# A change to a kernel

A Trainium2 kernel in raw Bass. Each change is traced through the code before it is run; then its result is given, and at the end why.

## The inputs

From the reference program:

~~~python
kernel_name = 'mk_dlrm_tower_d1_rec_r8_851d7a'
~~~

The reference program's inputs, by name, type and shape:

~~~text
dense_ctx: float32 [2048, 16]
ids: int32 [2048, 40]
tbl_0: float32 [1000, 64]
tbl_1: float32 [12500, 64]
tbl_2: float32 [1250, 64]
tbl_3: float32 [1250, 64]
tbl_4: float32 [125000, 64]
tbl_5: float32 [12500, 64]
tbl_6: float32 [12500, 64]
tbl_7: float32 [1000, 64]
tbl_8: float32 [125000, 64]
tbl_9: float32 [12500, 64]
tbl_10: float32 [1000, 64]
tbl_11: float32 [1000, 64]
tbl_12: float32 [1000, 64]
tbl_13: float32 [125000, 64]
tbl_14: float32 [1000, 64]
tbl_15: float32 [1250, 64]
tbl_16: float32 [1250, 64]
tbl_17: float32 [12500, 64]
tbl_18: float32 [1000, 64]
tbl_19: float32 [1250, 64]
tbl_20: float32 [1000, 64]
tbl_21: float32 [1000, 64]
tbl_22: float32 [1250, 64]
tbl_23: float32 [12500, 64]
tbl_24: float32 [1250, 64]
tbl_25: float32 [12500, 64]
tbl_26: float32 [12500, 64]
tbl_27: float32 [1000, 64]
tbl_28: float32 [1250, 64]
tbl_29: float32 [1000, 64]
tbl_30: float32 [1000, 64]
tbl_31: float32 [1000, 64]
tbl_32: float32 [1000, 64]
tbl_33: float32 [1000, 64]
tbl_34: float32 [1000, 64]
tbl_35: float32 [1000, 64]
tbl_36: float32 [1000, 64]
tbl_37: float32 [1000, 64]
tbl_38: float32 [1000, 64]
tbl_39: float32 [1000, 64]
W_top1: float32 [796, 512]
b_top1: float32 [512]
W_top2: float32 [512, 256]
b_top2: float32 [256]
W_top3: float32 [256, 1]
L0_rec_param: float32 [64, 780, 64]
~~~

## The kernel

This version passes the check below.

~~~python
from contextlib import ExitStack
from itertools import product
import concourse.bass as bass
import numpy as np
from concourse import mybir
F32 = mybir.dt.float32
I32 = mybir.dt.int32
ALU = mybir.AluOpType
ACT = mybir.ActivationFunctionType
AX = mybir.AxisListType
P = 128
FIELDS = 40
E = 64
B = 2048
CH = 512
NCH = B // CH
BT = CH // P
DENSE = 16
H1, H2 = 512, 256
DUOS = FIELDS // 2
KEPT = 4
ROWS = 2 * KEPT
BATCH = 4
FIELD_UNITS = []
for _m in range(1, DUOS):
    FIELD_UNITS += [("full", _m, _k) for _k in range(KEPT if _m >= KEPT else 0, _m)]
    if _m % 2:
        FIELD_UNITS.append(("diag", _m - 1, _m))
NF = len(FIELD_UNITS) // BATCH
NS = DUOS - KEPT
BATCHES = []
for _j in range(NF):
    BATCHES.append(("fields", _j))
    if _j % 2 and _j // 2 < NS:
        BATCHES.append(("samples", KEPT + _j // 2))
NB = len(BATCHES)
NU = BATCH * NB
AT = {x: n for n, x in enumerate(BATCHES)}
assert NU == 200 and NF * BATCH == len(FIELD_UNITS)
QUADS = BATCH // 2
SLOTS = 16
GROUP_BATCHES = SLOTS // QUADS
FGROUPS = -(-NF // GROUP_BATCHES)
SGROUPS = NS * 2 * ROWS // P
PER_GROUP = NS // SGROUPS
GROUPS = [("fields", 0), ("fields", 1), ("samples", 0), ("fields", 2), ("fields", 3), ("samples", 1), ("fields", 4)]
NG = len(GROUPS)
GROUP_NO = {x: n for n, x in enumerate(GROUPS)}
assert NG == FGROUPS + SGROUPS and SGROUPS * PER_GROUP == NS
DENSE_ROW = 2 * (NF * QUADS - (FGROUPS - 1) * SLOTS)
assert DENSE_ROW + DENSE <= 32
RING = 3
PROD = 2 * BATCH
DPROD = 3
RAW = 4
STAGE = 4
ZS = 10
TURN = 10
FLIGHT = 4
FIRST = {0: 0}
LAST = {}
for _b, (_kind, _x) in enumerate(BATCHES):
    for _i in range(BATCH):
        _u = BATCH * _b + _i
        _used = FIELD_UNITS[BATCH * _x + _i][1:] if _kind == "fields" else (_x,)
        for _d in _used:
            LAST[_d] = _u
        for _d in range(max(_used) + 1):
            FIRST.setdefault(_d, _u)
AUX_AT = {}
DUO_AT = {}
_at = 0
for _c in range(NCH):
    for _d in range(DUOS):
        _at = min(_at + TURN, NU * _c + FIRST[_d])
        DUO_AT[_c, _d] = _at
        AUX_AT.setdefault(_at, []).append(("duo", _c, _d))
for _c in range(NCH):
    AUX_AT.setdefault(NU * _c + BATCH * (AT["samples", 11] + 3), []).append(("turn", _c, 0))
for _c in range(NCH - 1):
    AUX_AT.setdefault(NU * (_c + 1) + BATCH, []).append(("turn", _c, 1))
    for _m, _x in zip(range(5, 19, 2), [("h1", _c, 0), ("h1", _c, 1), ("h1", _c, 2), ("h1", _c, 3), ("h2", _c, 0), ("h2", _c, 1), ("y", _c, 0)]):
        AUX_AT.setdefault(NU * (_c + 1) + BATCH * AT["samples", _m] + 3, []).append(_x)
AUX = [x for at in sorted(AUX_AT) for x in AUX_AT[at]]
AUX_NO = {x: n for n, x in enumerate(AUX)}
PLACE = {}
FREED = {}
_until = []
for _c in range(NCH):
    for _d in range(0, DUOS, 2):
        _free = [n for n, last in enumerate(_until) if last + RING + 1 < DUO_AT[_c, _d]]
        _n = _free[0] if _free else len(_until)
        FREED[_c, _d] = _until[_n] if _free else None
        _until[_n : _n + 1] = [NU * _c + max(LAST[_d], LAST[_d + 1])]
        PLACE[_c, _d], PLACE[_c, _d + 1] = 2 * _n, 2 * _n + 1
PLACES = 2 * len(_until)
def pair_index(r, c):
    return r * (2 * FIELDS - 1 - r) // 2 + c - r - 1
def fm_mlp_kernel(nc, dense_t, ids_t, tables, param_b, W1g, b1t, W2t, b2t, W3t, out):
    out_v = out.rearrange("(a n) o -> a (n o)", n=CH)
    with ExitStack() as ctx:
        def sb(name, shape, dt=F32):
            return ctx.enter_context(nc.sbuf_tensor(name, shape, dt))
        def sem(name):
            return ctx.enter_context(nc.semaphore(name))
        ident = sb("ident", [P, P])
        sel = sb("sel", [P, 62])
        idx = sb("idx", [P, NCH, FIELDS, BT], I32)
        kept = sb("kept", [P, 2, BT, KEPT * P])
        stage = sb("stage", [P, STAGE, BT, P])
        emb = sb("emb", [P, PLACES, CH])
        raw = sb("raw", [P, RAW, BATCH * P])
        prod = sb("prod", [P, PROD, 2, CH])
        act_prod = sb("act_prod", [P, BT, 2, CH])
        dve_prod = sb("dve_prod", [P, DPROD, 2, CH])
        sums = sb("sums", [P, BT, NS * 2 * ROWS])
        z = sb("z", [P, ZS, CH])
        W1 = sb("W1", [P, NG, H1])
        W2 = sb("W2", [P, H1 // P, H2])
        W3 = sb("W3", [P, H2 // P])
        b1 = sb("b1", [P, H1 // P])
        b2 = sb("b2", [P, H2 // P])
        h1 = sb("h1", [P, H1 // P, CH])
        h2 = sb("h2", [P, H2 // P, CH])
        y_out = sb("y_out", [1, CH])
        ring = ctx.enter_context(nc.psum_tensor("ring", [P, RING, 2, CH], F32))
        z_ps = ctx.enter_context(nc.psum_tensor("z_ps", [P, CH], F32))
        aux = ctx.enter_context(nc.psum_tensor("aux", [P, CH], F32))
        first_idx_loaded = sem("first_idx_loaded")
        idx_loaded = sem("idx_loaded")
        consts_loaded = sem("consts_loaded")
        consts_made = sem("consts_made")
        ident_zero = sem("ident_zero")
        sel_zero = sem("sel_zero")
        pool_waited = sem("pool_waited")
        kept_gathered = [[sem(f"kept_gathered{i}_{j}") for j in range(KEPT)] for i in range(2)]
        stage_gathered = [sem(f"stage_gathered{i}") for i in range(STAGE)]
        raw_loaded = [sem(f"raw_loaded{i}") for i in range(RAW)]
        unit_ready = sem("unit_ready")
        prod_done = sem("prod_done")
        act_reduced = sem("act_reduced")
        dve_reduced = sem("dve_reduced")
        group_summed = sem("group_summed")
        z_saved = sem("z_saved")
        dense_loaded = sem("dense_loaded")
        aux_ready = sem("aux_ready")
        aux_saved = sem("aux_saved")
        tail_ready = sem("tail_ready")
        tail_saved = sem("tail_saved")
        stored = sem("stored")
        def staged(c, d):
            if d < KEPT:
                return kept[:, c % 2, :, P * d : P * d + P], kept_gathered[c % 2][d], c // 2
            n = NS * c + d - KEPT
            return stage[:, n % STAGE, :, :], stage_gathered[n % STAGE], n // STAGE
        def z_place(c, kind, g):
            return (NG * c + GROUP_NO[kind, g]) % ZS
        def z_tenant(c, kind, g):
            return (NG * c + GROUP_NO[kind, g] - ZS) // NG
        def sampled(c, m, t):
            return BT * (NS * c + m - KEPT - m % 2) // 2 + t
        def sums_of(m):
            return slice(2 * ROWS * (m - KEPT), 2 * ROWS * (m - KEPT + 1))
        block = ctx.enter_context(nc.Block())
        @block.sync
        def _(sp):
            def load_weights(n):
                if n >= RAW:
                    sp.wait_ge(unit_ready, BATCH * (n - RAW + 1))
                sp.dma_start(raw[:, n % RAW, :], param_b[n % NB]).then_inc(raw_loaded[n % RAW], 16)
            def load_dense(c):
                sp.wait_ge(z_saved, FGROUPS * (c + 1))
                sp.dma_start(
                    z[DENSE_ROW : DENSE_ROW + DENSE, z_place(c, "fields", FGROUPS - 1), :],
                    dense_t[:, CH * c : CH * c + CH],
                ).then_inc(dense_loaded, 16)
            sp.dma_start(idx[:, 0, :, :], ids_t[:, 0, :, :]).then_inc(first_idx_loaded, 16)
            for n in range(2):
                load_weights(n)
            sp.dma_start(idx[:, 1:, :, :], ids_t[:, 1:, :, :]).then_inc(idx_loaded, 16)
            for n in range(2, RAW):
                load_weights(n)
            sp.dma_start(b1[:], b1t).then_inc(consts_loaded, 16)
            sp.dma_start(b2[:], b2t).then_inc(consts_loaded, 16)
            sp.dma_start(W3[:], W3t).then_inc(consts_loaded, 16)
            sp.dma_start(W1[:], W1g).then_inc(consts_loaded, 16)
            sp.dma_start(W2[:], W2t).then_inc(consts_loaded, 16)
            for n in range(RAW, NCH * NB):
                load_weights(n)
                if n >= NB and n % NB == RAW + 1:
                    load_dense(n // NB - 1)
            load_dense(NCH - 1)
        @block.gpsimd
        def _(pool):
            pool.memset(ident[:], 0.0).then_inc(ident_zero, 1)
            pool.wait_ge(ident_zero, 1)
            pool.affine_select(
                out=ident[:], in_=ident[:], compare_op=ALU.not_equal, fill=1.0, base=0, pattern=[[-1, P]],
                channel_multiplier=1,
            ).then_inc(consts_made, 1)
            pool.wait_ge(first_idx_loaded, 16)
            pool.sem_inc(pool_waited, 1)
            for n in range(NCH * DUOS):
                c, d = divmod(n, DUOS)
                to, landed, times = staged(c, d)
                if n == DUOS:
                    pool.wait_ge(idx_loaded, 16)
                if d < KEPT:
                    if c >= 2:
                        pool.wait_ge(prod_done, NU * (c - 2) + BATCH * (AT["samples", DUOS - 1] + 1))
                else:
                    at = NS * c + d - KEPT - STAGE
                    if at >= 0:
                        pool.wait_ge(aux_ready, AUX_NO["duo", at // NS, at % NS + KEPT] + 1)
                if n:
                    _, landed_last, times_last = staged((n - 1) // DUOS, (n - 1) % DUOS)
                    pool.wait_ge(landed_last, 16 * 2 * BT * (times_last + 1))
                    pool.sem_inc(pool_waited, 1)
                for i, (f, t) in enumerate(product((2 * d, 2 * d + 1), range(BT))):
                    if i == FLIGHT:
                        pool.wait_ge(landed, 16 * (2 * BT * times + FLIGHT))
                        pool.sem_inc(pool_waited, 1)
                    pool.indirect_dma_start(
                        to[:, t, E * (f % 2) : E * (f % 2) + E], None, tables[f],
                        bass.IndirectOffsetOnAxis(ap=idx[:, c, f, t : t + 1], axis=0),
                    ).then_inc(landed, 16)
        @block.scalar
        def _(act):
            def save_aux(kind, c, n):
                act.wait_ge(aux_ready, AUX_NO[kind, c, n] + 1)
                if kind == "duo":
                    if n % 2 == 0 and FREED[c, n] is not None:
                        act.wait_ge(prod_done, FREED[c, n] + 1)
                    act.activation(emb[:, PLACE[c, n], :], aux[:], ACT.Copy).then_inc(aux_saved, 1)
                elif kind == "turn":
                    if z_tenant(c, "samples", n) >= 0:
                        act.wait_ge(aux_ready, AUX_NO["h1", z_tenant(c, "samples", n), H1 // P - 1] + 1)
                    act.activation(z[:, z_place(c, "samples", n), :], aux[:], ACT.Copy).then_inc(aux_saved, 1)
                elif kind == "h1":
                    if (c, n) == (0, 0):
                        act.wait_ge(consts_loaded, 16 * 5)
                    act.activation(h1[:, n, :], aux[:], ACT.Relu, bias=b1[:, n : n + 1]).then_inc(aux_saved, 1)
                elif kind == "h2":
                    act.activation(h2[:, n, :], aux[:], ACT.Relu, bias=b2[:, n : n + 1]).then_inc(aux_saved, 1)
                else:
                    if c:
                        act.wait_ge(stored, 16 * c)
                    act.activation(y_out[:], aux[0:1, :], ACT.Copy).then_inc(aux_saved, 1)
                    act.wait_ge(aux_saved, AUX_NO[kind, c, n] + 1)
                    act.dma_start(out_v[c : c + 1, :], y_out[:]).then_inc(stored, 16)
            def save_z(c, g):
                act.wait_ge(group_summed, FGROUPS * c + g + 1)
                if z_tenant(c, "fields", g) >= 0:
                    act.wait_ge(aux_ready, AUX_NO["h1", z_tenant(c, "fields", g), H1 // P - 1] + 1)
                act.activation(z[:, z_place(c, "fields", g), :], z_ps[:], ACT.Copy).then_inc(z_saved, 1)
            def reduce(c, m, t):
                if c and t == 0 and (m - KEPT) % PER_GROUP == 0:
                    act.wait_ge(aux_ready, AUX_NO["turn", c - 1, (m - KEPT) // PER_GROUP] + 1)
                act.wait_ge(prod_done, NU * c + BATCH * AT["samples", m] + t + 1)
                for j in range(2 * ROWS):
                    part = act_prod[:, t, j // ROWS, E * (j % ROWS) : E * (j % ROWS) + E]
                    at = sums_of(m).start + j
                    op = act.activation(part, part, ACT.Copy, accum_out=sums[:, t, at : at + 1])
                op.then_inc(act_reduced, 1)
            for n in range(NCH * NB):
                for t in range(BT):
                    c, b = divmod(n - 1 - t, NB)
                    if c >= 0 and BATCHES[b][0] == "samples" and BATCHES[b][1] % 2 == 0:
                        reduce(c, BATCHES[b][1], t)
                for u in range(BATCH * n, BATCH * n + BATCH):
                    for kind, c, i in AUX_AT.get(u, ()):
                        save_aux(kind, c, i)
                c, b = divmod(n - 1, NB)
                if c >= 0 and BATCHES[b][0] == "fields":
                    j = BATCHES[b][1]
                    if j % GROUP_BATCHES == GROUP_BATCHES - 1 or j == NF - 1:
                        save_z(c, j // GROUP_BATCHES)
            last = NCH - 1
            save_z(last, FGROUPS - 1)
            act.wait_ge(tail_ready, 1)
            act.activation(z[:, z_place(last, "samples", 1), :], aux[:], ACT.Copy).then_inc(tail_saved, 1)
            for m in range(H1 // P):
                act.wait_ge(tail_ready, 1 + m + 1)
                act.activation(h1[:, m, :], ring[:, m // 2, m % 2, :], ACT.Relu, bias=b1[:, m : m + 1]).then_inc(
                    tail_saved, 1
                )
            for m in range(H2 // P):
                act.wait_ge(tail_ready, 1 + H1 // P + m + 1)
                act.activation(h2[:, m, :], ring[:, 2, m, :], ACT.Relu, bias=b2[:, m : m + 1]).then_inc(tail_saved, 1)
            act.wait_ge(tail_ready, 1 + H1 // P + H2 // P + 1)
            act.wait_ge(stored, 16 * last)
            act.activation(y_out[:], aux[0:1, :], ACT.Copy).then_inc(tail_saved, 1)
            act.wait_ge(tail_saved, 1 + H1 // P + H2 // P + 1)
            act.dma_start(out_v[last : last + 1, :], y_out[:]).then_inc(stored, 16)
            act.wait_ge(stored, 16 * NCH)
        @block.vector
        def _(dve):
            def reduce(c, m, t):
                if c and t == 0 and (m - KEPT) % PER_GROUP == 1:
                    dve.wait_ge(aux_ready, AUX_NO["turn", c - 1, (m - KEPT) // PER_GROUP] + 1)
                dve.wait_ge(prod_done, NU * c + BATCH * AT["samples", m] + t + 1)
                dve.tensor_reduce(
                    sums[:, t, sums_of(m)], dve_prod[:, sampled(c, m, t) % DPROD, :, :].rearrange("p a (j e) -> p (a j) e", e=E), AX.X,
                    ALU.add,
                ).then_inc(dve_reduced, 1)
            dve.memset(sel[:], 0.0).then_inc(sel_zero, 1)
            dve.wait_ge(sel_zero, 1)
            dve.memset(sel[0:E, 30:31], 1.0).then_inc(consts_made, 1)
            dve.memset(sel[E:P, 31:32], 1.0).then_inc(consts_made, 1)
            unreduced = None
            for n in range(NCH * NU):
                c, u = divmod(n, NU)
                kind, x = BATCHES[u // BATCH]
                t = u % BATCH
                dve.wait_ge(unit_ready, n + 1)
                if kind == "fields":
                    shape, m, k = FIELD_UNITS[BATCH * x + t]
                    if shape == "full":
                        by = emb[:, PLACE[c, k] : PLACE[c, k] + 1, :].to_broadcast([P, 2, CH])
                    else:
                        by = emb[:, PLACE[c, m] : PLACE[c, m] + 2, :]
                    to = prod[:, (BATCH * (NF * c + x) + t) % PROD, :, :]
                else:
                    by = kept[:, c % 2, t : t + 1, :].to_broadcast([P, 2, CH])
                    made = sampled(c, x, t)
                    if x % 2 == 0:
                        if made >= BT:
                            dve.wait_ge(act_reduced, made - BT + 1)
                        to = act_prod[:, t, :, :]
                    else:
                        if made >= DPROD:
                            dve.wait_ge(dve_reduced, made - DPROD + 1)
                        to = dve_prod[:, made % DPROD, :, :]
                dve.tensor_tensor(to, ring[:, n % RING, :, :], by, ALU.mult).then_inc(prod_done, 1)
                if unreduced:
                    reduce(*unreduced)
                unreduced = (c, x, t) if kind == "samples" and x % 2 else None
        @block.tensor
        def _(pe):
            pe.wait_ge(consts_made, 3)
            def layer1(to, c, m, groups):
                for g in groups:
                    mm = pe.matmul(
                        to, W1[:, g, P * m : P * m + P], z[:, (NG * c + g) % ZS, :], start=(g == 0), stop=(g == NG - 1)
                    )
                return mm
            def layer2(to, m, groups):
                for g in groups:
                    mm = pe.matmul(
                        to, W2[:, g, P * m : P * m + P], h1[:, g, :], start=(g == 0), stop=(g == H1 // P - 1)
                    )
                return mm
            def layer3(to):
                for g in range(H2 // P):
                    mm = pe.matmul(to, W3[:, g : g + 1], h2[:, g, :], start=(g == 0), stop=(g == H2 // P - 1))
                return mm
            def turn_sums(c, g):
                pe.wait_ge(act_reduced, BT * (NS * c + PER_GROUP * (g + 1)) // 2)
                pe.wait_ge(dve_reduced, BT * (NS * c + PER_GROUP * (g + 1)) // 2)
                for t in range(BT):
                    mm = pe.transpose(aux[:, P * t : P * t + P], sums[:, t, P * g : P * g + P], ident[:])
                return mm
            def spare_bank(kind, c, n):
                no = AUX_NO[kind, c, n]
                if no:
                    pe.wait_ge(aux_saved, no)
                if kind == "duo":
                    source, landed, times = staged(c, n)
                    pe.wait_ge(landed, 16 * 2 * BT * (times + 1))
                    for t in range(BT):
                        mm = pe.transpose(aux[:, P * t : P * t + P], source[:, t, :], ident[:])
                elif kind == "turn":
                    mm = turn_sums(c, n)
                elif kind == "h1":
                    if n == 0:
                        pe.wait_ge(consts_loaded, 16 * 5)
                        pe.wait_ge(dense_loaded, 16 * (c + 1))
                    mm = layer1(aux[:], c, n, range(NG))
                elif kind == "h2":
                    mm = layer2(aux[:], n, range(H1 // P))
                else:
                    mm = layer3(aux[0:1, :])
                mm.then_inc(aux_ready, 1)
            def make_unit(n):
                c, u = divmod(n, NU)
                kind, x = BATCHES[u // BATCH]
                t = u % BATCH
                at = n // BATCH
                if t == 0:
                    pe.wait_ge(raw_loaded[at % RAW], 16 * (at // RAW + 1))
                newest = max([d for d in range(DUOS) if FIRST[d] == u], default=0)
                if newest:
                    pe.wait_ge(aux_saved, AUX_NO["duo", c, newest] + 1)
                if n >= RING:
                    pe.wait_ge(prod_done, n - RING + 1)
                if kind == "fields":
                    shape, m, k = FIELD_UNITS[BATCH * x + t]
                    odd = m if shape == "full" else k
                    w = raw[:, at % RAW, P * t : P * t + P]
                    pe.matmul(ring[:, n % RING, 0, :], w[0:E], emb[0:E, PLACE[c, m], :], start=True, stop=True)
                    pe.matmul(
                        ring[:, n % RING, 1, :], w[E:P], emb[E:P, PLACE[c, odd], :], start=True, stop=True
                    ).then_inc(unit_ready, 1)
                else:
                    columns = emb[:, PLACE[c, x], P * t : P * t + P]
                    pe.matmul(ring[:, n % RING, 0, :], columns[0:E], raw[0:E, at % RAW, :], start=True, stop=True)
                    pe.matmul(
                        ring[:, n % RING, 1, :], columns[E:P], raw[E:P, at % RAW, :], start=True, stop=True
                    ).then_inc(unit_ready, 1)
            def sum_batch(c, j):
                pe.wait_ge(prod_done, NU * c + BATCH * (AT["fields", j] + 1))
                g = j // GROUP_BATCHES
                if j % GROUP_BATCHES == 0 and c + g:
                    pe.wait_ge(z_saved, FGROUPS * c + g)
                for i in range(QUADS):
                    slot = (QUADS * j + i) % SLOTS
                    for q in range(4):
                        mm = pe.matmul(
                            z_ps[32 * q : 32 * q + 32, :], sel[:, 30 - 2 * slot : 62 - 2 * slot],
                            prod[:, (BATCH * (NF * c + j) + 2 * i + q // 2) % PROD, q % 2, :],
                            start=(slot == 0), stop=(slot == SLOTS - 1 or (j == NF - 1 and i == QUADS - 1)),
                        )
                if j % GROUP_BATCHES == GROUP_BATCHES - 1 or j == NF - 1:
                    mm.then_inc(group_summed, 1)
            for n in range(NCH * NU):
                for kind, c, i in AUX_AT.get(n, ()):
                    spare_bank(kind, c, i)
                make_unit(n)
                c, b = divmod(n // BATCH - 1, NB)
                if n % BATCH == BATCH - 1 and c >= 0 and BATCHES[b][0] == "fields":
                    sum_batch(c, BATCHES[b][1])
            last = NCH - 1
            sum_batch(last, NF - 1)
            pe.wait_ge(aux_saved, len(AUX))
            turn_sums(last, SGROUPS - 1).then_inc(tail_ready, 1)
            pe.wait_ge(z_saved, FGROUPS * NCH - 1)
            for m in range(H1 // P):
                layer1(ring[:, m // 2, m % 2, :], last, m, range(NG - 2))
            pe.wait_ge(tail_saved, 1)
            pe.wait_ge(dense_loaded, 16 * NCH)
            for m in range(H1 // P):
                layer1(ring[:, m // 2, m % 2, :], last, m, range(NG - 2, NG)).then_inc(tail_ready, 1)
            for m in range(H2 // P):
                if m == 0:
                    for g in range(H1 // P):
                        pe.wait_ge(tail_saved, 1 + g + 1)
                        mm = layer2(ring[:, 2, m, :], m, [g])
                else:
                    mm = layer2(ring[:, 2, m, :], m, range(H1 // P))
                mm.then_inc(tail_ready, 1)
            pe.wait_ge(tail_saved, 1 + H1 // P + H2 // P)
            layer3(aux[0:1, :]).then_inc(tail_ready, 1)
def kernel(**inputs):
    import concourse.bacc as bacc
    from concourse.bass_utils import run_bass_kernel_spmd
    nc = bacc.Bacc("TRN2", target_bir_lowering=False, num_devices=1)
    W = {k: np.asarray(v) for k, v in inputs.items()}
    param = W["L0_rec_param"]
    param_b = np.zeros((NB, 2, E, BATCH, 2, E), param.dtype)
    W1g = np.zeros((P, NG, H1), W["W_top1"].dtype)
    for b, (kind, x) in enumerate(BATCHES):
        for i, side in product(range(BATCH), range(2)):
            if kind == "samples":
                for h in range(2):
                    r, c = 2 * i + h, 2 * x + side
                    param_b[b, side, :, i, h] = param[:, pair_index(r, c)]
                    g, row = divmod(2 * ROWS * (x - KEPT) + ROWS * side + r, P)
                    W1g[row, GROUP_NO["samples", g]] = W["W_top1"][pair_index(r, c)]
                continue
            shape, m, k = FIELD_UNITS[BATCH * x + i]
            q, j = divmod(2 * (BATCH * x + i) + side, 4)
            g, slot = divmod(q, SLOTS)
            for h in range(2):
                row = 32 * j + 2 * slot + h
                if shape == "full":
                    r, c = 2 * k + h, 2 * m + side
                    param_b[b, side, :, i, h] = param[:, pair_index(r, c)]
                elif side == 0 and h == 1:
                    r, c = 2 * m, 2 * m + 1
                    param_b[b, side, :, i, h] = param[:, pair_index(r, c)].T
                elif side == 1 and h == 0:
                    r, c = 2 * k, 2 * k + 1
                    param_b[b, side, :, i, h] = param[:, pair_index(r, c)]
                else:
                    continue
                W1g[row, GROUP_NO["fields", g]] = W["W_top1"][pair_index(r, c)]
    W1g[DENSE_ROW : DENSE_ROW + DENSE, NG - 1] = W["W_top1"][-DENSE:]
    arrays = {
        "dense_t": np.ascontiguousarray(W["dense_ctx"].T),
        "ids_t": np.ascontiguousarray(W["ids"].reshape(NCH, BT, P, FIELDS).transpose(2, 0, 3, 1)),
        "param_b": param_b.reshape(NB, P, BATCH * P),
        "W1g": W1g,
        "b1t": np.ascontiguousarray(W["b_top1"].reshape(H1 // P, P).T),
        "W2t": np.ascontiguousarray(W["W_top2"].reshape(H1 // P, P, H2).transpose(1, 0, 2)),
        "b2t": np.ascontiguousarray(W["b_top2"].reshape(H2 // P, P).T),
        "W3t": np.ascontiguousarray(W["W_top3"].reshape(H2 // P, P).T),
    }
    for f in range(FIELDS):
        arrays[f"tbl_{f}"] = np.ascontiguousarray(W[f"tbl_{f}"])
    ap = {
        name: nc.dram_tensor(name, a.shape, mybir.dt.from_np(a.dtype), kind="ExternalInput").ap()
        for name, a in arrays.items()
    }
    out = nc.dram_tensor("out", (B, 1), F32, kind="ExternalOutput").ap()
    tables = [ap[f"tbl_{f}"] for f in range(FIELDS)]
    fm_mlp_kernel(
        nc, ap["dense_t"], ap["ids_t"], tables, ap["param_b"], ap["W1g"], ap["b1t"], ap["W2t"], ap["b2t"], ap["W3t"],
        out,
    )
    r = run_bass_kernel_spmd(nc, [arrays], core_ids=[0])
    return r.results[0]["out"]
~~~

## The check

Each version is built for the chip and then run in the instruction-level simulator with its race detector on. The run must end, and the outputs must be finite and agree with the reference within bounds. A version can fail by a data race, a semaphore race, a deadlock, NaN or inf, wrong values, a read of memory that it has not written, or a refusal by the build. The simulator fills memory that was never written with NaN and refuses most reads of bytes that still belong to an earlier tile.

## Change 1, to the kernel above

~~~diff
--- before.py
+++ after.py
@@ -28,6 +28,8 @@
         FIELD_UNITS.append(("diag", _m - 1, _m))
 NF = len(FIELD_UNITS) // BATCH
 NS = DUOS - KEPT
+DVE_SUMS = [KEPT + i for i in (1, 4, 7, 10, 13, 15)]
+ACT_SUMS = [m for m in range(KEPT, DUOS) if m not in DVE_SUMS]
 BATCHES = []
 for _j in range(NF):
     BATCHES.append(("fields", _j))
@@ -52,9 +54,10 @@
 RING = 3
 PROD = 2 * BATCH
 DPROD = 3
+APROD = 6
 RAW = 4
 STAGE = 4
-ZS = 10
+ZS = 11
 TURN = 10
 FLIGHT = 4
 FIRST = {0: 0}
@@ -79,8 +82,9 @@
     AUX_AT.setdefault(NU * _c + BATCH * (AT["samples", 11] + 3), []).append(("turn", _c, 0))
 for _c in range(NCH - 1):
     AUX_AT.setdefault(NU * (_c + 1) + BATCH, []).append(("turn", _c, 1))
-    for _m, _x in zip(range(5, 19, 2), [("h1", _c, 0), ("h1", _c, 1), ("h1", _c, 2), ("h1", _c, 3), ("h2", _c, 0), ("h2", _c, 1), ("y", _c, 0)]):
-        AUX_AT.setdefault(NU * (_c + 1) + BATCH * AT["samples", _m] + 3, []).append(_x)
+    for _m, _x in zip(DVE_SUMS, [("h1", _c, 0), ("h1", _c, 1), ("h1", _c, 2), ("h1", _c, 3), ("h2", _c, 0), ("h2", _c, 1)]):
+        AUX_AT.setdefault(NU * (_c + 1) + BATCH * (AT["samples", _m] + 1), []).append(_x)
+    AUX_AT.setdefault(NU * (_c + 2) - 1, []).append(("y", _c, 0))
 AUX = [x for at in sorted(AUX_AT) for x in AUX_AT[at]]
 AUX_NO = {x: n for n, x in enumerate(AUX)}
 PLACE = {}
@@ -111,7 +115,7 @@
         emb = sb("emb", [P, PLACES, CH])
         raw = sb("raw", [P, RAW, BATCH * P])
         prod = sb("prod", [P, PROD, 2, CH])
-        act_prod = sb("act_prod", [P, BT, 2, CH])
+        act_prod = sb("act_prod", [P, APROD, 2, CH])
         dve_prod = sb("dve_prod", [P, DPROD, 2, CH])
         sums = sb("sums", [P, BT, NS * 2 * ROWS])
         z = sb("z", [P, ZS, CH])
@@ -158,7 +162,10 @@
         def z_tenant(c, kind, g):
             return (NG * c + GROUP_NO[kind, g] - ZS) // NG
         def sampled(c, m, t):
-            return BT * (NS * c + m - KEPT - m % 2) // 2 + t
+            by = DVE_SUMS if m in DVE_SUMS else ACT_SUMS
+            return BT * (len(by) * c + by.index(m)) + t
+        def group_end(c, by, g):
+            return BT * (len(by) * c + sum(1 for m in by if m < KEPT + PER_GROUP * (g + 1)))
         def sums_of(m):
             return slice(2 * ROWS * (m - KEPT), 2 * ROWS * (m - KEPT + 1))
         block = ctx.enter_context(nc.Block())
@@ -254,18 +261,20 @@
                     act.wait_ge(aux_ready, AUX_NO["h1", z_tenant(c, "fields", g), H1 // P - 1] + 1)
                 act.activation(z[:, z_place(c, "fields", g), :], z_ps[:], ACT.Copy).then_inc(z_saved, 1)
             def reduce(c, m, t):
-                if c and t == 0 and (m - KEPT) % PER_GROUP == 0:
-                    act.wait_ge(aux_ready, AUX_NO["turn", c - 1, (m - KEPT) // PER_GROUP] + 1)
+                g = (m - KEPT) // PER_GROUP
+                if c:
+                    act.wait_ge(aux_ready, AUX_NO["turn", c - 1, g] + 1)
                 act.wait_ge(prod_done, NU * c + BATCH * AT["samples", m] + t + 1)
                 for j in range(2 * ROWS):
-                    part = act_prod[:, t, j // ROWS, E * (j % ROWS) : E * (j % ROWS) + E]
+                    at = E * (j % ROWS)
+                    part = act_prod[:, sampled(c, m, t) % APROD, j // ROWS, at : at + E]
                     at = sums_of(m).start + j
                     op = act.activation(part, part, ACT.Copy, accum_out=sums[:, t, at : at + 1])
                 op.then_inc(act_reduced, 1)
             for n in range(NCH * NB):
-                for t in range(BT):
+                for t in reversed(range(BT)):
                     c, b = divmod(n - 1 - t, NB)
-                    if c >= 0 and BATCHES[b][0] == "samples" and BATCHES[b][1] % 2 == 0:
+                    if c >= 0 and BATCHES[b][0] == "samples" and BATCHES[b][1] in ACT_SUMS:
                         reduce(c, BATCHES[b][1], t)
                 for u in range(BATCH * n, BATCH * n + BATCH):
                     for kind, c, i in AUX_AT.get(u, ()):
@@ -296,7 +305,7 @@
         @block.vector
         def _(dve):
             def reduce(c, m, t):
-                if c and t == 0 and (m - KEPT) % PER_GROUP == 1:
+                if c and t == 0:
                     dve.wait_ge(aux_ready, AUX_NO["turn", c - 1, (m - KEPT) // PER_GROUP] + 1)
                 dve.wait_ge(prod_done, NU * c + BATCH * AT["samples", m] + t + 1)
                 dve.tensor_reduce(
@@ -323,10 +332,10 @@
                 else:
                     by = kept[:, c % 2, t : t + 1, :].to_broadcast([P, 2, CH])
                     made = sampled(c, x, t)
-                    if x % 2 == 0:
-                        if made >= BT:
-                            dve.wait_ge(act_reduced, made - BT + 1)
-                        to = act_prod[:, t, :, :]
+                    if x in ACT_SUMS:
+                        if made >= APROD:
+                            dve.wait_ge(act_reduced, made - APROD + 1)
+                        to = act_prod[:, made % APROD, :, :]
                     else:
                         if made >= DPROD:
                             dve.wait_ge(dve_reduced, made - DPROD + 1)
@@ -334,7 +343,10 @@
                 dve.tensor_tensor(to, ring[:, n % RING, :, :], by, ALU.mult).then_inc(prod_done, 1)
                 if unreduced:
                     reduce(*unreduced)
-                unreduced = (c, x, t) if kind == "samples" and x % 2 else None
+                unreduced = (c, x, t) if kind == "samples" and x in DVE_SUMS else None
+                if unreduced and t == BT - 1:
+                    reduce(*unreduced)
+                    unreduced = None
         @block.tensor
         def _(pe):
             pe.wait_ge(consts_made, 3)
@@ -355,8 +367,8 @@
                     mm = pe.matmul(to, W3[:, g : g + 1], h2[:, g, :], start=(g == 0), stop=(g == H2 // P - 1))
                 return mm
             def turn_sums(c, g):
-                pe.wait_ge(act_reduced, BT * (NS * c + PER_GROUP * (g + 1)) // 2)
-                pe.wait_ge(dve_reduced, BT * (NS * c + PER_GROUP * (g + 1)) // 2)
+                pe.wait_ge(act_reduced, group_end(c, ACT_SUMS, g))
+                pe.wait_ge(dve_reduced, group_end(c, DVE_SUMS, g))
                 for t in range(BT):
                     mm = pe.transpose(aux[:, P * t : P * t + P], sums[:, t, P * g : P * g + P], ident[:])
                 return mm
~~~

### Trace

**Step 1. The diff, hunk by hunk.**
- New lists `DVE_SUMS` = 5, 8, 11, 14, 17, 19 and `ACT_SUMS` = 4, 6, 7, 9, 10, 12, 13, 15, 16, 18 replace the even/odd split.
- `APROD = 6`; `ZS` goes from 10 to 11.
- `h1`/`h2` steps in `AUX_AT` move to the batch after each DVE sample; `y` moves to unit `NU * (_c + 2) - 1`.
- `act_prod` has 6 slots, not 4.
- `sampled` counts per list; `group_end` is new.
- ACT `reduce`: wait on `turn` for every call when `c`; slot is `sampled % APROD`; the `t` loop is reversed.
- DVE `reduce`: the `turn` wait comes at every `t == 0`.
- DVE product: waits `made - APROD + 1` on `act_reduced`.
- DVE: the `t == 3` reduction is issued at once.
- `turn_sums`: waits on `group_end`.

**Step 2. Constants.** Field units per m sum to 136, so NF = 34, NS = 16, NB = 50, NU = 200. Sample m is batch 3(m-4)+2: sample 4 is batch 2, sample 11 batch 23, sample 19 batch 47. PER_GROUP = 8; each group has 5 ACT and 3 DVE samples.

**Step 3. Does SBUF still hold everything?** `emb` needs PLACES. The duos of chunk 0 occupy 8 pairs: (6,7) and (8,9) reuse the pairs of (0,1) and (2,3). In chunk 1, the duos at units 138, 158 and 178 find nothing free (181+4 is not below 178), which makes 11 pairs. Duo 6 at 198 reuses the pair that ended at 181, and later duos find free pairs. PLACES = 22, 45056 bytes.
Per partition: ident 512, sel 248, idx 2560, kept 16384, stage 8192, emb 45056, raw 8192, prod 32768, act_prod 24576, dve_prod 12288, sums 4096, z 22528, W1 14336, W2 4096, W3/b1/b2 32, h1 8192, h2 4096, y_out 2048. The total is 210200. The Trainium skill's SBUF page gives 224 KiB less 16 KiB of descriptor scratch, about 208 KiB. The margin is about 2,600 bytes, enough for small alignment padding. PSUM is unchanged: 6+1+1 banks.

**Step 4. Are ACT reductions issued in the order that `act_reduced` counts?** For a sample at batch B, t=0 runs at n=B+1 and t=3 at n=B+4. ACT samples 6 and 7 are batches 8 and 11. At n=12 both t=3 of batch 8 and t=0 of batch 11 fall due. `reversed(range(BT))` puts t=3 first, giving indices 7 then 8. Every other pair is at least 3 batches apart, so the order matches `sampled`. The last one, sample 18 of chunk 3 at batch 194, ends at n=198, inside the 200 trips. The count reaches 160.

**Step 5. Reuse of `act_prod`.** Index 6 (sample 6, t=2) waits for `act_reduced` ≥ 1, so index 0 is finished; slot 0 is the same modulo 6. Index 10 (sample 7, t=2) waits for 5, which covers index 4, slot 4. ACT reads `sampled(c, m, t) % APROD`, the slot that DVE wrote. The increment is on the last of 16 activations; the PSUM page of the Trainium skill calls the ScalarE queue strict FIFO, and the increment rides on an engine instruction. The name `at` is reassigned only after `part` is built. Slots agree on both sides.

**Step 6. Can DVE and ACT wait for each other there?** For consecutive ACT samples at B and B+3, t=3 of the second waits for t=1 of the first, reduced at n=B+2. Before that ACT needs aux steps with u ≤ 4B+7 and `save_z` for batches ≤ B. PE issues all of those before unit 4B+15, and the `FREED` waits name earlier products. `group_summed` for batch B comes after unit 4B+7, before the unit where DVE stalls. No cycle.

**Step 7. The DVE reductions.** At t=3 the code issues the product, then the reduction of t=2, then that of t=3. The latter waits `prod_done` ≥ NU*c + 4*AT + 4, exactly its own product's n+1, already issued on that queue. `unreduced = None` prevents a repeat. With DPROD = 3, index 3 waits for `dve_reduced` ≥ 1; t=0 was reduced after t=1's product. Counts reach 24 per chunk, 96 at the end.

**Step 8. `sums` and the turns.** `group_end(0, ACT_SUMS, 0)` = 20, and 12 for DVE. Turn 0 is at unit 104. Sample 10 (batch 20) is finished by ACT at n=24; sample 11 (batch 23) by DVE just after unit 95. Both precede, and ACT needs no aux step at 104 to get there. Turn 1 at unit 204 needs 40 and 24; sample 18 ends at n=48 and sample 19 at unit 191. For the last chunk: 160 and 96, equal to the totals.
Could chunk 1 overwrite `sums` before the transposes read it? Every ACT call, and every DVE t=0, waits for `turn` (c-1, g). Chunk 1's group 1 first writes at sample 12, unit 304, after turn (0,1) at 204. This closes on those waits.

**Step 9. The moved MLP steps.** For chunk c they fall at offsets 24, 60, 96, 132 (h1), 168, 192 (h2) and 199 (y) of chunk c+1. Order is kept, and c=2's `y` at 799 is still inside 800 units and inside ACT's n=199. `spare_bank` waits `aux_saved` for all earlier steps, so h2 sees all h1 and y sees both h2. The h1(c,0) wait on `dense_loaded` at unit 224: the SP loads dense after weights 55, needing `unit_ready` 208 and `z_saved` 5, the latter from ACT n=50. Reachable.

**Step 10. The z ring of 11.** `z_tenant` is negative for chunk 1's groups 0 to 3 (indices 7 to 10). Group 4, fields 3, has index 11 and waits for h1(0,3), at unit 332; its save follows batch 46, about unit 388. Chunk 2 group 4 waits for h1(1,3) at 532, saved about 588. Chunk 3 waits for 732, saved about 788. `layer1` uses the same modulus. The tail overwrite of samples 1 replaces index 15, chunk 2, whose h1 steps PE finished before `tail_ready`. All waits can be met.

**Step 11. Output and tail.** `y` for c=2 saves `y_out`, waits for its own save, and stores; the tail waits `stored` ≥ 48 before rewriting. PE waits `aux_saved` ≥ len(AUX) before the tail uses `aux`, which now includes the late `y`.

**Step 12. Weighing.** No fault followed. The riskiest new access is the six-slot `act_prod` reuse with interleaved reductions, closed by `reversed(range(BT))` with `dve.wait_ge(act_reduced, made - APROD + 1)`. The remaining doubt is the SBUF margin of about 2,600 bytes. The forecast is a pass.

Verdict before the run: it passes the check (chance of passing: 90 in 100).

### Result

The version passed the check. It also gave the right result on a Trainium2 chip.

## Why change 1 passed

A near version failed with a data race:

~~~text
RaceCondition: Single-core race (core 0)
WRITE(act_prod) without proper synchronization with prior op WRITE(act_prod) which is Activation instruction #2558, but this WRITE is only synchronized with Activation instructions through #2557.
Prior Instruction I-5774 : ACT Activation wait:S[prod_done]>=744 out=[dt.float32@act_prod_set+1024:[[6144, 128], [1, 64]], dt.float32@sums_set+944:[[1024, 128], [1, 1]]] in=[dt.float32@act_prod_set+1024:[[6144, 128], [1, 64]], 0, 1, 0] func=ActivationFunctionType.Copy 
[cut]
~~~

From that version to this one:

~~~diff
--- before.py
+++ after.py
@@ -273,5 +273,5 @@
                 op.then_inc(act_reduced, 1)
             for n in range(NCH * NB):
-                for t in range(BT):
+                for t in reversed(range(BT)):
                     c, b = divmod(n - 1 - t, NB)
                     if c >= 0 and BATCHES[b][0] == "samples" and BATCHES[b][1] in ACT_SUMS:
~~~

The count semaphore `act_reduced` names a slot only if ACT finishes reductions in `sampled` order. Samples 3 batches apart fall due together: t=3 of the earlier and t=0 of the later in one trip. `for t in reversed(range(BT)):` runs the earlier first.

The near version has `for t in range(BT):`. The message's ACT instruction reads `act_prod_set+1024`, slot 1, with `prod_done` ≥ 744 = 600 + 140 + 4: chunk 3, sample 15, t=3, index 151. `sums_set+944` is 3·256 + 176, the first of its 16 activations. Forward order reduces index 152 (sample 16, t=0) just before it, raising the count to 152. DVE's write of index 157, also slot 1, waits `made - APROD + 1` = 152, so it is met while index 151 is unreduced. That fits "through #2557" against #2558; the writer's index is inferred, since the message is cut.

Earlier pairs (6/7, 9/10, 12/13) have the same swap; likely later ACT saves ordered them by way of PE. The rule, a wait covers only what the counted increments finished, comes from the code and message. The near version on a chip: not run.

The trace in hindsight. The forecast was right. Step 4 decided it: batches 8 and 11 meet at n=12, and the reversed loop issues index 7 before 8; step 12 named that line with the wait it protects. The same meeting occurs for 9/10, 12/13 and 15/16, which step 4 did not list; the near version fell at the last.

Step 3 is false in "Duo 6 at 198 reuses the pair that ended at 181": `_free[0]` takes the lowest-numbered free pair, which ended at 183 (183 + 4 < 198). The count of 11 pairs and the total of 210200 bytes stand. The result settles the open doubt over the margin of about 2,600 bytes.

To carry over. When a counting semaphore guards a rotating buffer and the reductions are issued in delayed, interleaved trips, list the trips where two samples fall due together and check that issue order equals the index order the wait assumes.
